# A change to a kernel

A Trainium2 kernel in raw Bass. Each change is traced through the code before it is run; then its result is given, and at the end why.

## The inputs

From the reference program:

~~~python
kernel_name = 'mk_adj_resnorm_d1_adj_r2_b0c785'
_drawn_inputs = setup_inputs
def setup_inputs(seed: int=0):
    np.random.seed(seed)
    _w = jnp.asarray
    def _rec_inputs():
        import jax
        import jax.numpy as jnp
        _gk = jax.random.key(seed)
        x = -0.0005207 + 1.001 * jax.random.normal(jax.random.fold_in(_gk, 1), (4096, 128), jnp.float32)
        _a = jax.random.bernoulli(jax.random.fold_in(_gk, 2), 0.00390625, (4096, 4096))
        _a = jnp.logical_or(_a, jnp.swapaxes(_a, -1, -2))
        _a = jnp.logical_or(_a, jnp.eye(4096, dtype=bool))
        adj = _a.astype(jnp.int32)
        return (x, adj)
    x, adj = _rec_inputs()
    def _L0_gnn_setup():
        import jax, jax.numpy as jnp
        import numpy as np
        N = 4096
        IN_CH = 128
        HID = 128
        NEG_INF = -1000000000.0
        key = jax.random.key(seed)
        ks = jax.random.split(key, 7)
        inlayer = jax.random.normal(ks[0], (N, IN_CH), dtype=jnp.float32)
        adj_mat = jax.random.randint(ks[1], (N, N), 0, 2, dtype=jnp.int32)
        s0 = (6.0 / (IN_CH + HID)) ** 0.5
        s1 = (6.0 / (HID + 1)) ** 0.5
        W = jax.random.uniform(ks[2], (HID, IN_CH), jnp.float32, -s0, s0)
        w1 = jax.random.uniform(ks[3], (1, HID), jnp.float32, -s1, s1)
        b1 = jax.random.uniform(ks[4], (1,), jnp.float32, -s1, s1)
        w2 = jax.random.uniform(ks[5], (1, HID), jnp.float32, -s1, s1)
        b2 = jax.random.uniform(ks[6], (1,), jnp.float32, -s1, s1)
        return {'inlayer': inlayer, 'adj_mat': adj_mat, 'W': W, 'w1': w1, 'b1': b1, 'w2': w2, 'b2': b2}
    _L0_gnn_all = _L0_gnn_setup()
    _L0_gnn_in = {k: v for k, v in _L0_gnn_all.items() if k in ('W', 'w1', 'b1', 'w2', 'b2')}
    del _L0_gnn_all
    return {'x': x, 'adj': adj, 'L0_gnn_W': _L0_gnn_in['W'], 'L0_gnn_w1': _L0_gnn_in['w1'], 'L0_gnn_b1': _L0_gnn_in['b1'], 'L0_gnn_w2': _L0_gnn_in['w2'], 'L0_gnn_b2': _L0_gnn_in['b2']}
def setup_inputs(seed=0):
    import zlib
    import numpy as np
    out = dict(_drawn_inputs(seed))
    spreads = {}
    factors = {}
    for name, (base, spread) in spreads.items():
        noise = np.random.default_rng([zlib.crc32(name.encode()), seed]).standard_normal(out[name].shape)
        drawn = base * np.exp(spread * noise) if base else spread * noise
        out[name] = jnp.asarray(drawn.astype(out[name].dtype))
    for name, factor in factors.items():
        out[name] = (out[name] * factor).astype(out[name].dtype)
    return out
~~~

## The kernel

This version passes the check below. Parts that the changes do not touch are left out, as marked.

~~~python
from contextlib import ExitStack
import concourse.bass as bass
from concourse import mybir
ALU = mybir.AluOpType
ACT = mybir.ActivationFunctionType
F32 = mybir.dt.float32
F16 = mybir.dt.float16
BF16 = mybir.dt.bfloat16
FP8 = mybir.dt.float8e5
I32 = mybir.dt.int32
U32 = mybir.dt.uint32
I8 = mybir.dt.int8
AX_X = mybir.AxisListType.X
P = 128
SQ = 32
NEG_SLOPE = 0.01
NEG_INF = 1.0e9
EPS = 1.0e-5
SCALE = 64.0
LOW = 2048.0
TINY = 2.0 ** -60
F2_SPAN = 13.8
F_ABS = 31.0
X_MAX = 510.0
X_MIN = 0.25
EDGE = -68.0
MINUS = 0x3C3C3C3C
PLUS = 0x80808080
def gat_kernel(nc, x, adj, W, w1, b1, w2, b2, out):
    N, D = x.shape
    NT = N // P
    QT = 4
    NQ = NT // QT
    A = P // SQ
    JA = N // A
    NK = JA // SQ
    KB = 4
    NB = NK // KB
    G = P // SQ
    DV = D + 1
    BCH = 4
    CN = NK // BCH
    NXB = NK // KB
    TB = G * JA
    adj_v = adj.rearrange("(t s g) (a c) -> t a s g c", s=SQ, g=G, a=A)
    x_cols = x.rearrange("(a b r k) d -> a r b (k d)", a=A, b=NB, r=SQ)
    x_g = x.rearrange("(t s g) d -> g s t d", s=SQ, g=G)
    out_g = out.rearrange("(q c s g) d -> q g s c d", c=QT, s=SQ, g=G)
    adj_g = adj.rearrange("(t s g) j -> t g s j", s=SQ, g=G)
    with ExitStack() as ctx:
        def sb(name, shape, dt):
            return ctx.enter_context(nc.sbuf_tensor(name, shape, dt))
        def sem(name):
            return ctx.enter_context(nc.semaphore(name))
# ... lines 55 to 60 left out
        xn = sb("xn", [P, NT, D], F32)
# ... lines 62 to 66 left out
        ybuf = post.rearrange("p s m c d -> p (s m c d)")[:, 0:NK * D].rearrange("p (h n d) -> p h n d", h=BCH, n=CN)
# ... lines 68 to 76 left out
        b12 = sb("b12", [P, 2], F32)
# ... lines 78 to 80 left out
        same = sb("same", [P, P], F32)
# ... lines 82 to 85 left out
        wrow = sb("wrow", [2, P], F32)
        f1s = sb("f1s", [P, A, NK], F32)
        alike = sb("alike", [P, P], F32)
        nf1l = sb("nf1l", [P, A * NK], F32)
        f1n = sb("f1n", [P, NT], F32)
# ... lines 91 to 94 left out
        gst = sb("gst", [P, 4], F32)
        rng = sb("rng", [P, 4], F32)
        flag = sb("flag", [P, 1], I32)
        nF2 = sb("nF2", [P, 1], F32)
        be = sb("be", [P, NK], F32)
        de = sb("de", [P, NK], F32)
        cs = sb("cs", [P, 2, NK], F32)
        gsum = sb("gsum", [P, NT], F32)
        mrow = sb("mrow", [P, NT], F32)
        ea = sb("ea", [P, 2, NT], F32)
# ... lines 105 to 107 left out
        xeps = sb("xeps", [P, DV], F32)
# ... lines 109 to 113 left out
        mhalf = sb("mhalf", [P, QT], F32)
# ... lines 115 to 120 left out
        ps = ctx.enter_context(nc.psum_tensor("ps", [P, 8, 512], F32))
        STAT_BANK = (3, 7)
        FIRST = 3
        w_in = sem("w_in")
        w12_in = sem("w12_in")
        b12_in = sem("b12_in")
        xl_in = [sem(f"xl_in{i}") for i in range(BCH)]
        xn_in = sem("xn_in")
        nat_in = [sem(f"nat_in{i}") for i in range(QT)]
        ident_zero = sem("ident_zero")
        same_step = sem("same_step")
# ... lines 132 to 144 left out
        f1_made = sem("f1_made")
        f1s_ready = sem("f1s_ready")
        alike_ready = sem("alike_ready")
        nf1_made = sem("nf1_made")
        nf1l_ready = sem("nf1l_ready")
        f1n_ready = sem("f1n_ready")
# ... lines 151 to 154 left out
        diag_ready = sem("diag_ready")
        gst_made = sem("gst_made")
        gst_ready = sem("gst_ready")
        nF2_ready = sem("nF2_ready")
        rng_step = sem("rng_step")
        exp_ready = sem("exp_ready")
        cs_ready = [sem(f"cs_ready{m}") for m in range(2)]
        den_hi = [sem(f"den_hi{m}") for m in range(2)]
        den_ready = [sem(f"den_ready{m}") for m in range(2)]
        rows_ready = sem("rows_ready")
        row_step = sem("row_step")
        ea_ready = sem("ea_ready")
        y_ready = [sem(f"y_ready{m}") for m in range(2)]
        hi_ready = [sem(f"hi_ready{m}") for m in range(2)]
        table_ready = [sem(f"table_ready{m}") for m in range(2)]
        xt1_ready = sem("xt1_ready")
        xsum_made = sem("xsum_made")
        xeps_ready = sem("xeps_ready")
        sign_ready = sem("sign_ready")
        cast_done = sem("cast_done")
        comb_done = sem("comb_done")
        turn_done = sem("turn_done")
        plus_ready = sem("plus_ready")
        sums_made = sem("sums_made")
        sums_out = sem("sums_out")
# ... lines 180 to 195 left out
        flag_ready = sem("flag_ready")
# ... lines 197 to 208 left out
        steps_begun = {e.engine: sem(f"steps_begun_{n}") for n, e in
                       (("sp", nc.sync), ("pe", nc.tensor), ("dve", nc.vector), ("pool", nc.gpsimd))}
        def xl_chunk(h):
            return xl.rearrange("p (n d) -> p n d", n=NK)[:, h * CN:(h + 1) * CN, :]
        def xv_chunk(h):
            return xv.rearrange("p (n d) -> p n d", n=NK)[:, h * CN:(h + 1) * CN, :]
        v2_rows = vsb[:, None, 0:D].to_broadcast([P, CN, D])
        EARLY = 4
        AHEAD = 3
        block = ctx.enter_context(nc.Block())
        def fast(eng):
            eng.wait_ge(flag_ready, 1)
            return eng.value_load(flag[0:1, 0:1], min_val=0, max_val=1)
        def apart(eng):
            eng.sem_inc(steps_begun[eng.engine], 1)
        def load_x(eng, a, h):
            bs = slice(h * NB // BCH, (h + 1) * NB // BCH)
            eng.dma_start(xl[a * SQ:(a + 1) * SQ, :].rearrange("r (b n) -> r b n", b=NB)[:, bs],
                          x_cols[a][:, bs]).then_inc(xl_in[h], 16)
        def load_part(eng, t, c, a):
            dst = nat[a * SQ:(a + 1) * SQ, c, :].rearrange("s (g c) -> s g c", g=G)
            eng.dma_start(dst, adj_v[t, a]).then_inc(nat_in[c], 16)
        def load_rows(eng, g0):
            eng.wait_ge(f1_made, 2)
            for g in range(g0, g0 + 2):
                eng.dma_start(xn[g * SQ:(g + 1) * SQ, :, :], x_g[g]).then_inc(xn_in, 16)
        @block.sync
        def _(sp):
            def load_near(t, c):
                for a in range(A // 2):
                    load_part(sp, t, c, a)
            def load_tile(q, c):
                sp.wait_ge(cast_done, QT * q + c - QT + 1)
                apart(sp)
                load_near(QT * q + c, c)
            sp.dma_start(wsb[0:P // 2, :], W[0:P // 2, :]).then_inc(w_in, 16)
            for a in range(A // 2):
                load_x(sp, a, 0)
            for h in range(1, BCH):
                for a in range(A // 2):
                    load_x(sp, a, h)
            for t in range(QT):
                load_near(t, t)
            for c in range(AHEAD):
                load_tile(1, c)
                if c == 1:
                    load_rows(sp, 0)
            go = fast(sp)
            with sp.If(go):
                def load_quad(q, first=0):
                    for c in range(first, QT):
                        load_tile(q, c)
                load_quad(1, first=AHEAD)
                load_quad(2)
                load_quad(3)
                with sp.Fori(2, NQ // 2) as turn:
                    load_quad(2 * turn)
                    load_quad(2 * turn + 1)
                sp.wait_ge(out_ready, NQ - 1)
                for g in range(G):
                    sp.dma_start(out_g[NQ - 2, g], ybt[g * SQ:(g + 1) * SQ, 0]).then_inc(last_stored, 16)
                for c in range(QT):
                    sp.wait_ge(last_ready, c + 1)
                    for g in range(G):
                        sp.dma_start(out_g[NQ - 1, g][:, c],
                                     post[g * SQ:(g + 1) * SQ, 1, 0, c, 0:D]).then_inc(last_stored, 16)
                sp.wait_ge(out_stored[0], 16 * G * (NQ // 2 - 1))
                sp.wait_ge(out_stored[1], 16 * G * (NQ // 2 - 1))
                sp.wait_ge(last_stored, 16 * G * (QT + 1))
            with sp.Else():
                for c in range(QT):
                    sp.wait_ge(nat_in[c], 16 * A * (2 if c < AHEAD else 1))
                sp.wait_ge(cast_done, EARLY)
                with sp.Fori(0, NQ) as q:
                    for c in range(QT):
                        for g in range(G):
                            sp.dma_start(nat[g * SQ:(g + 1) * SQ, 0, :], adj_g[QT * q + c, g]).then_inc(g_adj_in, 16)
                        sp.wait_ge(g_out_ready, QT * q + c + 1)
                        apart(sp)
                        for g in range(G):
                            sp.dma_start(out_g[q, g][:, c],
                                         ybt[g * SQ:(g + 1) * SQ, 1, 0, :]).then_inc(g_stored, 16)
                        sp.wait_ge(g_stored, 16 * G * (QT * q + c + 1))
                        apart(sp)
            sp.nop()
        @block.gpsimd
        def _(pool):
            pool.dma_start(b12[:, 0:1], b1.partition_broadcast(P)).then_inc(b12_in, 16)
            pool.dma_start(b12[:, 1:2], b2.partition_broadcast(P)).then_inc(b12_in, 16)
            pool.memset(ident[:, :], 0.0).then_inc(ident_zero, 1)
            pool.memset(same[:, :], 1.0).then_inc(same_step, 1)
            pool.memset(ones[:, :], 1.0)
            pool.memset(mhalf[:, :], -0.5)
            pool.memset(xeps[:, D:DV], LOW * TINY)
            pool.wait_ge(ident_zero, 1)
            pool.affine_select(out=ident[:, :], in_=ident[:, :], compare_op=ALU.not_equal, fill=1.0,
                               base=0, pattern=[[-1, P]], channel_multiplier=1).then_inc(consts_ready, 1)
            pool.wait_ge(same_step, 1)
            pool.affine_select(out=same[:, :], in_=same[:, :], compare_op=ALU.is_ge, fill=0.0, base=0,
                               pattern=[[-SQ, A], [0, SQ]], channel_multiplier=1).then_inc(same_step, 1)
            pool.wait_ge(same_step, 2)
            pool.affine_select(out=same[:, :], in_=same[:, :], compare_op=ALU.is_ge, fill=0.0, base=SQ - 1,
                               pattern=[[SQ, A], [0, SQ]], channel_multiplier=-1).then_inc(consts_ready, 1)
            go = fast(pool)
            with pool.If(go):
                def rows(q, s):
                    pool.wait_ge(mv_ready, q + 1)
                    apart(pool)
                    pool.tensor_scalar(nmr[:, s], mv[:, s, :, 0], -1.0, None, ALU.mult)
                    pool.tensor_scalar(vpe[:, :], mv[:, s, :, 1], EPS, None, ALU.add).then_inc(pool_step, 1)
                    pool.wait_ge(pool_step, 2 * q + 1)
                    pool.tensor_tensor(rstd[:, s], vpe[:, :], mhalf[:, :], ALU.pow).then_inc(pool_step, 1)
                    pool.wait_ge(pool_step, 2 * q + 2)
                    pool.tensor_tensor(nmr[:, s], nmr[:, s], rstd[:, s], ALU.mult).then_inc(rstd_ready, 1)
                def store(q, s):
                    pool.wait_ge(out_ready, q + 1)
                    apart(pool)
                    for g in range(G):
                        pool.dma_start(out_g[q, g], ybt[g * SQ:(g + 1) * SQ, s]).then_inc(out_stored[s], 16)
                rows(0, 0)
                with pool.Fori(1, NQ // 2) as turn:
                    rows(2 * turn - 1, 1)
                    store(2 * turn - 2, 0)
                    rows(2 * turn, 0)
                    store(2 * turn - 1, 1)
                for c in range(QT):
                    pool.wait_ge(last_var_ready, c + 1)
                    pool.tensor_tensor(rstd_l[:, c:c + 1], vpe_l[:, c:c + 1], mhalf[:, 0:1],
                                       ALU.pow).then_inc(last_rstd_ready, 1)
            with pool.Else():
                with pool.Fori(0, NT) as t:
                    pool.wait_ge(mv_ready, t + 1)
                    apart(pool)
                    pool.tensor_scalar(vpe[:, 0:1], mv[:, 0, 0, 1:2], EPS, None, ALU.add).then_inc(pool_step, 1)
                    pool.wait_ge(pool_step, t + 1)
                    pool.tensor_tensor(rstd[:, 0, 0:1], vpe[:, 0:1], mhalf[:, 0:1], ALU.pow).then_inc(g_rstd, 1)
            pool.nop()
        @block.scalar
        def _(act):
            act.dma_start(wrow[0:1, :], w1).then_inc(w12_in, 16)
            act.dma_start(wrow[1:2, :], w2).then_inc(w12_in, 16)
            act.dma_start(wsb[P // 2:P, :], W[P // 2:P, :]).then_inc(w_in, 16)
            for h in range(BCH):
                for a in range(A // 2, A):
                    load_x(act, a, h)
            def load_far(t, c):
                for a in range(A // 2, A):
                    load_part(act, t, c, a)
            def signs(t, c, between=None):
                for g in range(G):
                    ins = act.activation(sgn[:, c, g * JA:(g + 1) * JA], f2b[:, :], ACT.Sign,
                                         bias=nf1l[:, bass.ds(G * t + g, 1)], scale=-1.0)
                    if g == 1 and between:
                        between()
                ins.then_inc(sign_ready, 1)
            def xT_out(b):
                act.wait_ge(x_turned, b + 1)
                act.activation(xT[:, b * 512:(b + 1) * 512], ps[:, 4 + b % 2, :], ACT.Copy,
                               accum_out=xt8[:, b:b + 1]).then_inc(xT_ready, 1)
            def f2_sums(n0, n1):
                act.wait_ge(xv_ready, 1)
                for n in range(n0, n1):
                    ins = act.activation(junk[:, n * D:(n + 1) * D], xv[:, n * D:(n + 1) * D], ACT.Copy, accum_out=f2raw[:, n:n + 1])
                ins.then_inc(f2raw_act, 1)
            def square(h):
                act.wait_ge(xl_in[h], 16 * A)
                if h == 0:
                    act.wait_ge(f2raw_act, 2)
                else:
                    act.wait_ge(squares_ready, h)
                act.activation(junk[:, :], xl[:, h * CN * D:(h + 1) * CN * D], ACT.Square,
                               accum_out=squares[:, h:h + 1]).then_inc(squares_ready, 1)
            def scales(m, src):
                act.wait_ge(exp_ready, 2 - m)
                act.activation(cs[:, m, :], src[:, :], ACT.Copy, scale=SCALE * LOW).then_inc(cs_ready[m], 1)
                act.activation(btv[m][:, :, D], src[:, :], ACT.Copy, scale=SCALE).then_inc(den_hi[m], 1)
            def split_x(m, h):
                act.wait_ge(y_ready[m], h + 1)
                act.activation(btv[m][:, h * CN:(h + 1) * CN, 0:D], ybuf[:, h], ACT.Copy,
                               scale=1.0 / LOW).then_inc(hi_ready[m], 1)
            act.wait_ge(consts_ready, 1)
            act.activation(ac[:, 0, 0:1], ones[:, 0:1], ACT.Copy)
            for t in range(QT):
                load_far(t, t)
            xT_out(0)
            f2_sums(0, 4)
            xT_out(1)
            f2_sums(4, 8)
            xT_out(2)
            square(0)
            xT_out(3)
            act.wait_ge(f2l_ready, 1)
            act.activation(de[:, :], f2l[:, :], ACT.Exp, scale=NEG_SLOPE).then_inc(exp_ready, 1)
            scales(1, de)
            xT_out(4)
            act.wait_ge(nF2_ready, 1)
            act.activation(be[:, :], f2l[:, :], ACT.Exp, bias=nF2[:, 0:1]).then_inc(exp_ready, 1)
            scales(0, be)
            act.wait_ge(f2b_ready, 1)
            act.wait_ge(nf1l_ready, 1)
            signs(0, 0, between=lambda: xT_out(5))
            xT_out(6)
            split_x(1, 0)
            xT_out(7)
            split_x(1, 1)
            act.wait_ge(cast_done, 1)
            load_far(QT, 0)
            split_x(1, 2)
            signs(1, 1, between=lambda: split_x(1, 3))
            square(1)
            signs(2, 2, between=lambda: square(2))
            square(3)
            act.wait_ge(cast_done, 2)
            load_far(QT + 1, 1)
            load_rows(act, 2)
            act.wait_ge(nf1l_ready, 2)
            split_x(0, 0)
            split_x(0, 1)
            act.wait_ge(cast_done, 3)
            load_far(QT + 2, 2)
            signs(3, 3, between=lambda: split_x(0, 2))
            split_x(0, 3)
            act.wait_ge(ea_ready, 1)
            act.activation(ac[:, :, :], ea[:, :, :], ACT.Exp).then_inc(rows_ready, 1)
            act.wait_ge(rows_ready, 1)
            act.activation(ac[:, 0, :], ac[:, 0, :], ACT.Copy, scale=0.5).then_inc(rows_ready, 1)
            go = fast(act)
            with act.If(go):
                def ahead(q, c, n, loaded=False):
                    t, slot = QT * q + c + n, (c + n) % QT
                    act.wait_ge(comb_done, t - QT + 1)
                    if not loaded:
                        load_far(t, slot)
                    signs(t, slot)
                def evacuate(q, s, c):
                    act.wait_ge(sums_made, QT * q + c + 1)
                    if c == 0 and not (isinstance(q, int) and q < 2):
                        act.wait_ge(total_ready, q - 1)
                    for m in range(2):
                        ins = act.activation(post[:, s, m, c, :], ps[:, 2 * c + m, 0:2 * DV], ACT.Copy,
                                             scale=ac[:, m, bass.ds(QT * q + c, 1)])
                    ins.then_inc(sums_out, 1)
                def normalise(q, s):
                    act.wait_ge(rstd_ready, q + 1)
                    for c in range(QT):
                        ins = act.activation(ybt[:, s, c, :], ybt[:, s, c, :], ACT.Identity,
                                             bias=nmr[:, s, c:c + 1], scale=rstd[:, s, c:c + 1])
                    ins.then_inc(out_ready, 1)
                LEAD = 6
                def quad(q, s, leads=(LEAD,) * QT):
                    for c in range(QT):
                        if c < len(leads):
                            ahead(q, c, leads[c])
                        evacuate(q, s, c)
                        if c == 3 and not (isinstance(q, int) and q < 1):
                            normalise(q - 1, 1 - s)
# ... lines 465 to 492 left out
        def _(dve):
            def xv_product(h):
                dve.wait_ge(xl_in[h], 16 * A)
                dve.tensor_tensor(xv_chunk(h), xl_chunk(h), v2_rows, ALU.mult).then_inc(xv_ready, 1)
            def f2_sum(h):
                dve.wait_ge(xv_ready, h + 1)
                dve.tensor_reduce(f2raw[:, h * CN:(h + 1) * CN], xv_chunk(h), AX_X, ALU.add).then_inc(f2raw_ready, 1)
            def f2_rows():
                dve.transpose(f2b.rearrange("p (b r k) -> p b k r", r=SQ, k=KB),
                              f2l.rearrange("p (b k o) -> p b k o", k=KB, o=1).to_broadcast([P, NB, KB, SQ])
                              ).then_inc(f2b_ready, 1)
            def spread_f1(part, n0, n1, bank, at):
                w = n1 - n0
                dve.wait_ge(f1_made, part + 1)
                dve.scalar_tensor_tensor(out=f1s[:, :, n0:n1],
                                         in0=ps[:, bank, None, at:at + w].to_broadcast([P, A, w]),
                                         scalar=b12[:, 0:1],
                                         in1=same.rearrange("p (a s) -> p a s", a=A)[:, :, 0:1].to_broadcast([P, A, w]),
                                         op0=ALU.add, op1=ALU.mult).then_inc(f1s_ready, 1)
            def stat_max(j, c0, c1):
                w = c1 - c0
                dve.wait_ge(stat_turned, j + 1)
                dve.tensor_reduce(stmax[0:w, j:j + 1], ps[0:w, STAT_BANK[j], P:2 * P], AX_X,
                                  ALU.max).then_inc(stmax_ready, 1)
                dve.wait_ge(stmax_ready, j + 1)
                dve.tensor_scalar(stdiag[0:w, c0:c1], ident[0:w, 0:w], stmax[0:w, j:j + 1], None,
                                  ALU.mult).then_inc(diag_ready, 1)
            def stat_out(j, c0, c1):
                dve.wait_ge(gst_made, j + 1)
                dve.tensor_copy(gst[:, c0:c1], ps[:, STAT_BANK[j], 64 + c0:64 + c1]).then_inc(gst_ready, 1)
                dve.wait_ge(gst_ready, j + 1)
            def scale_x(m, h):
                part = slice(h * CN, (h + 1) * CN)
                dve.tensor_tensor(ybuf[:, h], xl_chunk(h), cs[:, m, part, None].to_broadcast([P, CN, D]),
                                  ALU.mult).then_inc(y_ready[m], 1)
            def low_x(m, h):
                part = slice(h * CN, (h + 1) * CN)
                dve.wait_ge(hi_ready[m], h + 1)
                dve.scalar_tensor_tensor(out=btv[m][:, part, DV:DV + D], in0=btv[m][:, part, 0:D], scalar=-LOW,
                                         in1=ybuf[:, h], op0=ALU.mult, op1=ALU.add).then_inc(table_ready[m], 1)
            def low_den(m):
                dve.wait_ge(den_hi[m], 1)
                dve.scalar_tensor_tensor(out=btv[m][:, :, DV + D], in0=btv[m][:, :, D], scalar=-LOW, in1=cs[:, m, :],
                                         op0=ALU.mult, op1=ALU.add).then_inc(den_ready[m], 1)
            def cast(t, c, q):
                dve.wait_ge(nat_in[c], 16 * A * (q + 1))
                dve.tensor_scalar(mn[:, c % 2], nat[:, c], 0, EDGE, ALU.is_gt, ALU.mult).then_inc(cast_done, 1)
            def combine(t, c):
                dve.wait_ge(cast_done, t + 1)
                dve.wait_ge(sign_ready, t + 1)
                dve.scalar_tensor_tensor(out=mn_w[c % 2], in0=sgn_w[c], scalar=MINUS, in1=mn_w[c % 2],
                                         op0=ALU.bitwise_xor, op1=ALU.bitwise_and).then_inc(comb_done, 1)
            def turn(t, c):
                dve.wait_ge(comb_done, t + 1)
                if not (isinstance(t, int) and t < QT):
                    dve.wait_ge(sums_made, t - QT + 1)
                dve.transpose(turned[c].rearrange("p (b g s) -> p g b s", b=NB, g=G),
                              mn_w[c % 2].rearrange("p (g b r) -> p g b r", g=G, b=NB)).then_inc(turn_done, 1)
            def plus(t, c):
                dve.wait_ge(turn_done, t + 1)
                dve.tensor_scalar(plus_w[c], turned[c], PLUS, 1, ALU.bitwise_and,
                                  ALU.logical_shift_right).then_inc(plus_ready, 1)
            dve.wait_ge(consts_ready, 1)
            dve.tensor_reduce(pick[:, :], ident.rearrange("p (a r) -> p r a", a=A), AX_X,
                              ALU.add).then_inc(pick_ready, 1)
            dve.wait_ge(pick_ready, 1)
            dve.tensor_scalar(alike.rearrange("p (c s) -> p c s", c=A), pick[:, None, :].to_broadcast([P, A, SQ]),
                              -1.0, None, ALU.mult).then_inc(alike_ready, 1)
            dve.wait_ge(w12_made, 1)
            dve.tensor_copy(w12[:, :], ps[:, 6, 256:258]).then_inc(w12_ready, 1)
            dve.wait_ge(v_made, 1)
            dve.tensor_copy(vsb[:, :], ps[:, 6, 0:D + 2]).then_inc(vsb_ready, 1)
            dve.wait_ge(vsb_ready, 1)
            xv_product(0)
# ... lines 567 to 571 left out
            f2_sum(3)
            dve.wait_ge(f2raw_ready, BCH - 1)
            dve.wait_ge(f2raw_act, 2)
            dve.wait_ge(b12_in, 32)
            dve.tensor_scalar(f2l[:, :], f2raw[:, :], b12[:, 1:2], None, ALU.add).then_inc(f2l_ready, 1)
            dve.wait_ge(f2l_ready, 1)
            dve.tensor_reduce(stat[:, 0:1], f2l[:, :], AX_X, ALU.max)
# ... lines 579 to 583 left out
            stat_out(0, 0, 2)
            dve.tensor_scalar(nF2[:, :], gst[:, 0:1], -1.0, None, ALU.mult).then_inc(nF2_ready, 1)
            dve.wait_ge(nf1_made, 1)
            dve.tensor_copy(nf1l[:, 0:FIRST * KB], ps[:, 6, 384:384 + FIRST * KB]).then_inc(nf1l_ready, 1)
            dve.wait_ge(cs_ready[1], 1)
            scale_x(1, 0)
            cast(0, 0, 0)
            low_den(1)
            scale_x(1, 1)
            combine(0, 0)
            low_x(1, 0)
            turn(0, 0)
            scale_x(1, 2)
            low_x(1, 1)
            scale_x(1, 3)
            low_x(1, 2)
            spread_f1(1, FIRST * KB, NK, 7, 0)
            dve.wait_ge(xT_ready, NB)
            dve.tensor_reduce(xt1[:, :], xt8[:, :], AX_X, ALU.add).then_inc(xt1_ready, 1)
            low_x(1, 3)
            cast(1, 1, 0)
            dve.wait_ge(nf1_made, 2)
            for g in range(G):
                rows = slice(g * SQ, (g + 1) * SQ)
                dve.tensor_scalar(f1n[rows, :], ps[rows, 6, 128:256].rearrange("p (t g) -> p t g", g=G)[:, :, g], -1.0,
                                  None, ALU.mult).then_inc(f1n_ready, 1)
            dve.tensor_copy(nf1l[:, FIRST * KB:], ps[:, 6, 128 + FIRST * KB:256]).then_inc(nf1l_ready, 1)
            combine(1, 1)
            dve.wait_ge(xsum_made, 1)
            dve.tensor_scalar(xeps[:, 0:D], ps[:, 0, 0:D], LOW * TINY / N, None, ALU.mult).then_inc(xeps_ready, 1)
            turn(1, 1)
            dve.wait_ge(f1n_ready, G)
            dve.tensor_reduce(stat[:, 2:3], f1n[:, :], AX_X, ALU.max, apply_absolute_value=True)
            cast(2, 2, 0)
            dve.wait_ge(squares_ready, BCH)
            dve.tensor_reduce(stat[:, 3:4], squares[:, :], AX_X, ALU.add).then_inc(stat_ready, 1)
            combine(2, 2)
            dve.wait_ge(cs_ready[0], 1)
            low_den(0)
            scale_x(0, 0)
            stat_max(1, 2, 4)
            scale_x(0, 1)
            dve.wait_ge(y_ready[0], 2)
            turn(2, 2)
            plus(0, 0)
            low_x(0, 0)
            stat_out(1, 2, 4)
            plus(1, 1)
            dve.tensor_tensor(rng[:, 0:1], gst[:, 0:1], gst[:, 1:2], ALU.add).then_inc(rng_step, 1)
            dve.scalar_tensor_tensor(out=rng[:, 1:2], in0=gst[:, 0:1], scalar=gst[:, 1:2], in1=gst[:, 2:3],
                                     op0=ALU.max, op1=ALU.add).then_inc(rng_step, 1)
            low_x(0, 1)
            dve.wait_ge(rng_step, 2)
            dve.tensor_scalar(rng[:, 2:3], rng[:, 0:1], F2_SPAN, None, ALU.is_le).then_inc(rng_step, 1)
            dve.tensor_scalar(gsum[:, :], f1n[:, :], gst[:, 0:1], None, ALU.add).then_inc(row_step, 1)
            scale_x(0, 2)
            dve.wait_ge(rng_step, 3)
            dve.scalar_tensor_tensor(out=rng[:, 3:4], in0=rng[:, 1:2], scalar=F_ABS, in1=rng[:, 2:3],
                                     op0=ALU.is_le, op1=ALU.mult).then_inc(rng_step, 1)
            dve.wait_ge(row_step, 1)
            dve.scalar_tensor_tensor(out=mrow[:, :], in0=gsum[:, :], scalar=NEG_SLOPE, in1=gsum[:, :],
                                     op0=ALU.mult, op1=ALU.max).then_inc(row_step, 1)
            scale_x(0, 3)
            dve.wait_ge(rng_step, 4)
            dve.scalar_tensor_tensor(out=rng[:, 0:1], in0=gst[:, 3:4], scalar=X_MAX ** 2, in1=rng[:, 3:4],
                                     op0=ALU.is_le, op1=ALU.mult).then_inc(rng_step, 1)
            dve.wait_ge(row_step, 2)
            dve.tensor_tensor(ea[:, 0, :], gsum[:, :], mrow[:, :], ALU.subtract)
            dve.scalar_tensor_tensor(out=ea[:, 1, :], in0=f1n[:, :], scalar=NEG_SLOPE, in1=mrow[:, :],
                                     op0=ALU.mult, op1=ALU.subtract).then_inc(ea_ready, 1)
            plus(2, 2)
            dve.wait_ge(rng_step, 5)
            dve.scalar_tensor_tensor(out=flag[:, :], in0=gst[:, 3:4], scalar=X_MIN ** 2 * NK * D, in1=rng[:, 0:1],
                                     op0=ALU.is_ge, op1=ALU.mult).then_inc(flag_ready, 1)
            low_x(0, 2)
            cast(3, 3, 0)
            combine(3, 3)
            dve.wait_ge(y_ready[0], BCH)
            turn(3, 3)
            low_x(0, 3)
            plus(3, 3)
            go = fast(dve)
            with dve.If(go):
                def pair(u, q, h):
                    for t, c in [(2 * u + i, 2 * h + i) for i in range(2)]:
                        cast(t, c, q)
                        combine(t, c)
                        turn(t, c)
                        plus(t, c)
                def moments(q, s):
                    if isinstance(q, int) and q == 0:
                        dve.wait_ge(xn_in, 16 * G)
                        dve.wait_ge(xeps_ready, 1)
                    dve.wait_ge(sums_out, QT * (q + 1))
                    dve.tensor_tensor(post[:, s, 0], post[:, s, 0], post[:, s, 1], ALU.add).then_inc(sums_added, 1)
                    dve.wait_ge(sums_added, q + 1)
                    dve.tensor_tensor(post[:, s, 1, :, 0:DV], post[:, s, 0, :, DV:2 * DV],
                                      xeps[:, None, :].to_broadcast([P, QT, DV]), ALU.add).then_inc(low_lifted, 1)
                    dve.wait_ge(low_lifted, q + 1)
                    dve.scalar_tensor_tensor(out=ntot[:, :, :], in0=post[:, s, 1, :, 0:DV], scalar=1.0 / LOW,
                                             in1=post[:, s, 0, :, 0:DV], op0=ALU.mult,
                                             op1=ALU.add).then_inc(total_ready, 1)
                    dve.wait_ge(total_ready, q + 1)
                    dve.reciprocal(rec[:, :], ntot[:, :, D]).then_inc(rec_ready, 1)
# ... lines 688 to 691 left out
                    for c in range(QT):
                        dve.scalar_tensor_tensor(out=ybt[:, s, c, :], in0=ntot[:, c, 0:D], scalar=rec[:, c:c + 1],
                                                 in1=xn[:, bass.ds(QT * q + c, 1), :].rearrange("p o d -> p (o d)"),
                                                 op0=ALU.mult, op1=ALU.add).then_inc(y_done, 1)
                    dve.wait_ge(y_done, QT * (q + 1))
                    for c in range(QT):
# ... lines 698 to 700 left out
                    for c in range(QT):
                        ins = dve.bn_aggr(mv[:, s, c, :], bns[:, s, c, :])
                    ins.then_inc(mv_ready, 1)
                def quad(q, s):
                    pair(2 * q, q, 0)
                    moments(q - 2, s)
                    pair(2 * q + 1, q, 1)
# ... lines 708 to 715 left out
                TAIL = 7
                def finish(c):
                    t = QT * q + c
                    done = TAIL * c
                    def step(ins):
                        nonlocal done
                        done += 1
                        ins.then_inc(last_step, 1)
                        dve.wait_ge(last_step, done)
                    dve.wait_ge(sums_out, t + 1)
# ... lines 726 to 735 left out
                    dve.tensor_scalar(vpe_l[:, c:c + 1], mv[:, s, c, 1:2], EPS, None,
                                      ALU.add).then_inc(last_var_ready, 1)
                def normalise(c):
                    dve.wait_ge(last_rstd_ready, c + 1)
                    rows = post[:, s, 0, c, 0:D]
                    dve.tensor_scalar(rows, rows, mv[:, s, c, 0:1], rstd_l[:, c:c + 1],
                                      ALU.subtract, ALU.mult).then_inc(last_ready, 1)
                moments(NQ - 2, 0)
                dve.wait_ge(rstd_ready, NQ - 2)
# ... lines 745 to 749 left out
            with dve.Else():
# ... lines 751 to 756 left out
                for j in range(2 * A):
                    dve.wait_ge(g_f2_made, j + 1)
                    dve.tensor_copy(f2r[:, j * 512:(j + 1) * 512].rearrange("p (t g s) -> p t g s", g=G, s=SQ),
                                    ps[:, j % 2, :].rearrange("p (t s g) -> p t g s", g=G, s=SQ)).then_inc(g_f2_ready, 1)
                dve.wait_ge(g_f2_ready, 2 * A)
                dve.wait_ge(xn_in, 16 * G)
                STEPS = 7
                with dve.Fori(0, NT) as t:
                    dve.tensor_scalar(z, f2r, f1n[:, bass.ds(t, 1)], None, ALU.add).then_inc(g_step, 1)
                    dve.wait_ge(g_step, STEPS * t + 1)
                    dve.scalar_tensor_tensor(out=z, in0=z, scalar=NEG_SLOPE, in1=z, op0=ALU.mult,
# ... lines 768 to 798 left out
            def turn_stats(j, c0, c1):
                pe.wait_ge(stat_ready, j + 1)
                pe.transpose(ps[0:c1 - c0, STAT_BANK[j], P:2 * P], stat[:, c0:c1],
                             ident[:, :]).then_inc(stat_turned, 1)
            def widen_stats(j, c0, c1):
                pe.wait_ge(diag_ready, j + 1)
                pe.matmul(ps[:, STAT_BANK[j], 64 + c0:64 + c1], ones[0:c1 - c0, :], stdiag[0:c1 - c0, c0:c1],
                          start=True, stop=True).then_inc(gst_made, 1)
            def turn_x(b):
                pe.wait_ge(xl_in[b // 2], 16 * A)
                if b >= 2:
                    pe.wait_ge(xT_ready, b - 1)
                for k in range(KB):
                    n = b * KB + k
                    ins = pe.transpose(ps[:, 4 + b % 2, k * P:(k + 1) * P], xl[:, n * D:(n + 1) * D], ident[:, :])
                ins.then_inc(x_turned, 1)
            def f1_columns(b):
                pe.wait_ge(xT_ready, b + 1)
                for k in range(KB):
                    n = b * KB + k
                    bank, at = (6, 256 + n) if b < FIRST else (7, n - FIRST * KB)
                    ins = pe.matmul(ps[:, bank, at:at + 1], xT[:, n * P:(n + 1) * P], vsb[:, D:D + 1],
                                    start=True, stop=True)
                if b in (FIRST - 1, NB - 1):
                    ins.then_inc(f1_made, 1)
# ... lines 824 to 853 left out
            def edge_sums(c, m, n0=0, n1=NK):
                for n in range(n0, n1):
                    ins = pe.matmul(ps[:, 2 * c + m, 0:2 * DV], mask_f[c][m][:, n // KB, n % KB, :], btv[m][:, n, :],
                                    start=(n == 0), stop=(n == NK - 1))
                return ins
            def chunk_sums(t, m, h):
                pe.wait_ge(table_ready[m], h + 1)
                return edge_sums(t, m, h * CN, (h + 1) * CN)
            def plus_sums(h, tiles):
                for t in tiles:
                    pe.wait_ge(plus_ready, t + 1)
                    ins = chunk_sums(t, 0, h)
                    if h == BCH - 1:
                        ins.then_inc(sums_made, 1)
# ... lines 868 to 904 left out
                def tile(t, c):
                    pe.wait_ge(sums_out, t - QT + 1)
                    pe.wait_ge(turn_done, t + 1)
                    apart(pe)
                    edge_sums(c, 1)
                    pe.wait_ge(plus_ready, t + 1)
                    apart(pe)
                    edge_sums(c, 0).then_inc(sums_made, 1)
# ... lines 913 to 941 left out
_INS = ["x", "adj", "L0_gnn_W", "L0_gnn_w1", "L0_gnn_b1", "L0_gnn_w2", "L0_gnn_b2"]
def kernel(**inputs):
# ... lines 944 to 948 left out
    for name in _INS:
        a = np.ascontiguousarray(inputs[name])
        arrays[f"in_{name}"] = a
        args.append(nc.dram_tensor(f"in_{name}", a.shape, mybir.dt.from_np(a.dtype), kind="ExternalInput").ap())
    out = nc.dram_tensor("out", inputs["x"].shape, F32, kind="ExternalOutput").ap()
# ... lines 954 to 957 left out
~~~

## The check

Each version is built for the chip and then run in the instruction-level simulator with its race detector on. The run must end, and the outputs must be finite and agree with the reference within bounds. A version can fail by a data race, a semaphore race, a deadlock, NaN or inf, wrong values, a read of memory that it has not written, or a refusal by the build. The simulator fills memory that was never written with NaN and refuses most reads of bytes that still belong to an earlier tile. The race detector takes semaphore waits and drains, with what follows from them, as order. Queue order serves between TensorE's matmuls and transposes, except in the row-tile case below; on another engine it does not order a compute instruction's write after an earlier compute instruction's read, whatever the distance. It also counts as data races, when nothing orders them, two engines on one PSUM bank and 32-partition quadrant, reads included; two matmuls from different row tiles of one tiling mode into one bank and quadrant; and two Pool instructions in which different Q7 cores both read or both write the same 16 partitions, the cores being counted from each operand's start partition. A wait on an engine's compute instruction covers its earlier compute instructions. Most reads of SBUF or PSUM bytes last written under another tensor's name are refused, padding included.

## Change 1, to the kernel above

~~~diff
--- before.py
+++ after.py
@@ -164,6 +164,7 @@
         rows_ready = sem("rows_ready")
         row_step = sem("row_step")
         ea_ready = sem("ea_ready")
+        y_act = sem("y_act")
         y_ready = [sem(f"y_ready{m}") for m in range(2)]
         hi_ready = [sem(f"hi_ready{m}") for m in range(2)]
         table_ready = [sem(f"table_ready{m}") for m in range(2)]
@@ -228,10 +229,6 @@
         def load_part(eng, t, c, a):
             dst = nat[a * SQ:(a + 1) * SQ, c, :].rearrange("s (g c) -> s g c", g=G)
             eng.dma_start(dst, adj_v[t, a]).then_inc(nat_in[c], 16)
-        def load_rows(eng, g0):
-            eng.wait_ge(f1_made, 2)
-            for g in range(g0, g0 + 2):
-                eng.dma_start(xn[g * SQ:(g + 1) * SQ, :, :], x_g[g]).then_inc(xn_in, 16)
         @block.sync
         def _(sp):
             def load_near(t, c):
@@ -247,12 +244,11 @@
             for h in range(1, BCH):
                 for a in range(A // 2):
                     load_x(sp, a, h)
+            sp.wait_ge(xl_in[2], 16 * A // 2)
             for t in range(QT):
                 load_near(t, t)
             for c in range(AHEAD):
                 load_tile(1, c)
-                if c == 1:
-                    load_rows(sp, 0)
             go = fast(sp)
             with sp.If(go):
                 def load_quad(q, first=0):
@@ -293,22 +289,54 @@
             sp.nop()
         @block.gpsimd
         def _(pool):
-            pool.dma_start(b12[:, 0:1], b1.partition_broadcast(P)).then_inc(b12_in, 16)
-            pool.dma_start(b12[:, 1:2], b2.partition_broadcast(P)).then_inc(b12_in, 16)
             pool.memset(ident[:, :], 0.0).then_inc(ident_zero, 1)
-            pool.memset(same[:, :], 1.0).then_inc(same_step, 1)
+            pool.dma_start(wrow[0:1, :], w1).then_inc(w12_in, 16)
+            pool.dma_start(wrow[1:2, :], w2).then_inc(w12_in, 16)
             pool.memset(ones[:, :], 1.0)
-            pool.memset(mhalf[:, :], -0.5)
-            pool.memset(xeps[:, D:DV], LOW * TINY)
             pool.wait_ge(ident_zero, 1)
             pool.affine_select(out=ident[:, :], in_=ident[:, :], compare_op=ALU.not_equal, fill=1.0,
                                base=0, pattern=[[-1, P]], channel_multiplier=1).then_inc(consts_ready, 1)
+            pool.dma_start(b12[:, 0:1], b1.partition_broadcast(P)).then_inc(b12_in, 16)
+            pool.dma_start(b12[:, 1:2], b2.partition_broadcast(P)).then_inc(b12_in, 16)
+            pool.memset(same[:, :], 1.0).then_inc(same_step, 1)
+            pool.memset(mhalf[:, :], -0.5)
+            pool.memset(xeps[:, D:DV], LOW * TINY)
             pool.wait_ge(same_step, 1)
             pool.affine_select(out=same[:, :], in_=same[:, :], compare_op=ALU.is_ge, fill=0.0, base=0,
                                pattern=[[-SQ, A], [0, SQ]], channel_multiplier=1).then_inc(same_step, 1)
             pool.wait_ge(same_step, 2)
             pool.affine_select(out=same[:, :], in_=same[:, :], compare_op=ALU.is_ge, fill=0.0, base=SQ - 1,
                                pattern=[[SQ, A], [0, SQ]], channel_multiplier=-1).then_inc(consts_ready, 1)
+            pool.wait_ge(f1_made, 2)
+            pool.wait_ge(cast_done, 3)
+            for g in range(G):
+                pool.dma_start(xn[g * SQ:(g + 1) * SQ, :, :], x_g[g]).then_inc(xn_in, 16)
+            pool.wait_ge(f1n_ready, G)
+            pool.wait_ge(gst_ready, 2)
+            pool.tensor_scalar(gsum[:, :], f1n[:, :], gst[:, 0:1], None, ALU.add).then_inc(row_step, 1)
+            pool.tensor_scalar(ea[:, 1, :], f1n[:, :], NEG_SLOPE, None, ALU.mult).then_inc(row_step, 1)
+            pool.wait_ge(row_step, 2)
+            pool.tensor_scalar(mrow[:, :], gsum[:, :], 0.0, NEG_SLOPE, ALU.min, ALU.mult).then_inc(row_step, 1)
+            pool.tensor_scalar(ea[:, 0, :], gsum[:, :], 0.0, None, ALU.max).then_inc(row_step, 1)
+            pool.wait_ge(row_step, 4)
+            pool.tensor_tensor(mrow[:, :], mrow[:, :], ea[:, 0, :], ALU.add).then_inc(row_step, 1)
+            pool.wait_ge(row_step, 5)
+            pool.tensor_tensor(ea[:, 0, :], gsum[:, :], mrow[:, :], ALU.subtract)
+            pool.tensor_tensor(ea[:, 1, :], ea[:, 1, :], mrow[:, :], ALU.subtract).then_inc(ea_ready, 1)
+            pool.tensor_tensor(rng[:, 0:1], gst[:, 0:1], gst[:, 1:2], ALU.add).then_inc(rng_step, 1)
+            pool.tensor_scalar(rng[:, 1:2], gst[:, 0:1], gst[:, 1:2], None, ALU.max).then_inc(rng_step, 1)
+            pool.wait_ge(rng_step, 2)
+            pool.tensor_tensor(rng[:, 1:2], rng[:, 1:2], gst[:, 2:3], ALU.add).then_inc(rng_step, 1)
+            pool.tensor_scalar(rng[:, 0:1], rng[:, 0:1], F2_SPAN, None, ALU.is_le).then_inc(rng_step, 1)
+            pool.tensor_scalar(rng[:, 2:3], gst[:, 3:4], X_MAX ** 2, None, ALU.is_le).then_inc(rng_step, 1)
+            pool.tensor_scalar(rng[:, 3:4], gst[:, 3:4], X_MIN ** 2 * NK * D, None, ALU.is_ge).then_inc(rng_step, 1)
+            pool.wait_ge(rng_step, 6)
+            pool.tensor_scalar(rng[:, 1:2], rng[:, 1:2], F_ABS, None, ALU.is_le).then_inc(rng_step, 1)
+            pool.tensor_tensor(rng[:, 2:3], rng[:, 2:3], rng[:, 3:4], ALU.mult).then_inc(rng_step, 1)
+            pool.wait_ge(rng_step, 8)
+            pool.tensor_tensor(rng[:, 0:1], rng[:, 0:1], rng[:, 1:2], ALU.mult).then_inc(rng_step, 1)
+            pool.wait_ge(rng_step, 9)
+            pool.tensor_scalar(flag[:, :], rng[:, 0:1], rng[:, 2:3], None, ALU.mult).then_inc(flag_ready, 1)
             go = fast(pool)
             with pool.If(go):
                 def rows(q, s):
@@ -345,8 +373,6 @@
             pool.nop()
         @block.scalar
         def _(act):
-            act.dma_start(wrow[0:1, :], w1).then_inc(w12_in, 16)
-            act.dma_start(wrow[1:2, :], w2).then_inc(w12_in, 16)
             act.dma_start(wsb[P // 2:P, :], W[P // 2:P, :]).then_inc(w_in, 16)
             for h in range(BCH):
                 for a in range(A // 2, A):
@@ -382,21 +408,43 @@
                 act.wait_ge(exp_ready, 2 - m)
                 act.activation(cs[:, m, :], src[:, :], ACT.Copy, scale=SCALE * LOW).then_inc(cs_ready[m], 1)
                 act.activation(btv[m][:, :, D], src[:, :], ACT.Copy, scale=SCALE).then_inc(den_hi[m], 1)
+            def scale_act(h):
+                act.wait_ge(cs_ready[0], 1)
+                act.wait_ge(table_ready[1], h + 1)
+                for i in range(CN):
+                    ins = act.activation(ybuf[:, h, i], xl_chunk(h)[:, i], ACT.Copy,
+                                         scale=cs[:, 0, h * CN + i:h * CN + i + 1])
+                ins.then_inc(y_act, 1)
+            def rows_out():
+                act.wait_ge(nf1_made, 2)
+                for g in range(G):
+                    rows = slice(g * SQ, (g + 1) * SQ)
+                    act.activation(f1n[rows, :], ps[rows, 6, 128:256].rearrange("p (t g) -> p t g", g=G)[:, :, g],
+                                   ACT.Copy, scale=-1.0).then_inc(f1n_ready, 1)
+                act.activation(nf1l[:, FIRST * KB:], ps[:, 6, 128 + FIRST * KB:256], ACT.Copy).then_inc(nf1l_ready, 1)
+                act.wait_ge(xsum_made, 1)
+                act.activation(xeps[:, 0:D], ps[:, 0, 0:D], ACT.Copy, scale=LOW * TINY / N).then_inc(xeps_ready, 1)
             def split_x(m, h):
-                act.wait_ge(y_ready[m], h + 1)
+                if m == 0 and h >= 2:
+                    act.wait_ge(y_act, h - 1)
+                else:
+                    act.wait_ge(y_ready[m], h + 1)
                 act.activation(btv[m][:, h * CN:(h + 1) * CN, 0:D], ybuf[:, h], ACT.Copy,
                                scale=1.0 / LOW).then_inc(hi_ready[m], 1)
             act.wait_ge(consts_ready, 1)
             act.activation(ac[:, 0, 0:1], ones[:, 0:1], ACT.Copy)
-            for t in range(QT):
-                load_far(t, t)
             xT_out(0)
+            load_far(0, 0)
             f2_sums(0, 4)
             xT_out(1)
             f2_sums(4, 8)
             xT_out(2)
             square(0)
+            load_far(1, 1)
             xT_out(3)
+            load_far(2, 2)
+            square(1)
+            square(2)
             act.wait_ge(f2l_ready, 1)
             act.activation(de[:, :], f2l[:, :], ACT.Exp, scale=NEG_SLOPE).then_inc(exp_ready, 1)
             scales(1, de)
@@ -407,6 +455,7 @@
             act.wait_ge(f2b_ready, 1)
             act.wait_ge(nf1l_ready, 1)
             signs(0, 0, between=lambda: xT_out(5))
+            load_far(3, 3)
             xT_out(6)
             split_x(1, 0)
             xT_out(7)
@@ -415,18 +464,20 @@
             load_far(QT, 0)
             split_x(1, 2)
             signs(1, 1, between=lambda: split_x(1, 3))
-            square(1)
-            signs(2, 2, between=lambda: square(2))
+            rows_out()
+            def next_tile():
+                act.wait_ge(cast_done, 2)
+                load_far(QT + 1, 1)
+            signs(2, 2, between=next_tile)
             square(3)
-            act.wait_ge(cast_done, 2)
-            load_far(QT + 1, 1)
-            load_rows(act, 2)
             act.wait_ge(nf1l_ready, 2)
-            split_x(0, 0)
-            split_x(0, 1)
+            signs(3, 3, between=lambda: split_x(0, 0))
             act.wait_ge(cast_done, 3)
             load_far(QT + 2, 2)
-            signs(3, 3, between=lambda: split_x(0, 2))
+            split_x(0, 1)
+            scale_act(2)
+            split_x(0, 2)
+            scale_act(3)
             split_x(0, 3)
             act.wait_ge(ea_ready, 1)
             act.activation(ac[:, :, :], ea[:, :, :], ACT.Exp).then_inc(rows_ready, 1)
@@ -602,22 +653,14 @@
             dve.tensor_reduce(xt1[:, :], xt8[:, :], AX_X, ALU.add).then_inc(xt1_ready, 1)
             low_x(1, 3)
             cast(1, 1, 0)
-            dve.wait_ge(nf1_made, 2)
-            for g in range(G):
-                rows = slice(g * SQ, (g + 1) * SQ)
-                dve.tensor_scalar(f1n[rows, :], ps[rows, 6, 128:256].rearrange("p (t g) -> p t g", g=G)[:, :, g], -1.0,
-                                  None, ALU.mult).then_inc(f1n_ready, 1)
-            dve.tensor_copy(nf1l[:, FIRST * KB:], ps[:, 6, 128 + FIRST * KB:256]).then_inc(nf1l_ready, 1)
             combine(1, 1)
-            dve.wait_ge(xsum_made, 1)
-            dve.tensor_scalar(xeps[:, 0:D], ps[:, 0, 0:D], LOW * TINY / N, None, ALU.mult).then_inc(xeps_ready, 1)
             turn(1, 1)
+            cast(2, 2, 0)
             dve.wait_ge(f1n_ready, G)
             dve.tensor_reduce(stat[:, 2:3], f1n[:, :], AX_X, ALU.max, apply_absolute_value=True)
-            cast(2, 2, 0)
+            combine(2, 2)
             dve.wait_ge(squares_ready, BCH)
             dve.tensor_reduce(stat[:, 3:4], squares[:, :], AX_X, ALU.add).then_inc(stat_ready, 1)
-            combine(2, 2)
             dve.wait_ge(cs_ready[0], 1)
             low_den(0)
             scale_x(0, 0)
@@ -629,36 +672,12 @@
             low_x(0, 0)
             stat_out(1, 2, 4)
             plus(1, 1)
-            dve.tensor_tensor(rng[:, 0:1], gst[:, 0:1], gst[:, 1:2], ALU.add).then_inc(rng_step, 1)
-            dve.scalar_tensor_tensor(out=rng[:, 1:2], in0=gst[:, 0:1], scalar=gst[:, 1:2], in1=gst[:, 2:3],
-                                     op0=ALU.max, op1=ALU.add).then_inc(rng_step, 1)
             low_x(0, 1)
-            dve.wait_ge(rng_step, 2)
-            dve.tensor_scalar(rng[:, 2:3], rng[:, 0:1], F2_SPAN, None, ALU.is_le).then_inc(rng_step, 1)
-            dve.tensor_scalar(gsum[:, :], f1n[:, :], gst[:, 0:1], None, ALU.add).then_inc(row_step, 1)
-            scale_x(0, 2)
-            dve.wait_ge(rng_step, 3)
-            dve.scalar_tensor_tensor(out=rng[:, 3:4], in0=rng[:, 1:2], scalar=F_ABS, in1=rng[:, 2:3],
-                                     op0=ALU.is_le, op1=ALU.mult).then_inc(rng_step, 1)
-            dve.wait_ge(row_step, 1)
-            dve.scalar_tensor_tensor(out=mrow[:, :], in0=gsum[:, :], scalar=NEG_SLOPE, in1=gsum[:, :],
-                                     op0=ALU.mult, op1=ALU.max).then_inc(row_step, 1)
-            scale_x(0, 3)
-            dve.wait_ge(rng_step, 4)
-            dve.scalar_tensor_tensor(out=rng[:, 0:1], in0=gst[:, 3:4], scalar=X_MAX ** 2, in1=rng[:, 3:4],
-                                     op0=ALU.is_le, op1=ALU.mult).then_inc(rng_step, 1)
-            dve.wait_ge(row_step, 2)
-            dve.tensor_tensor(ea[:, 0, :], gsum[:, :], mrow[:, :], ALU.subtract)
-            dve.scalar_tensor_tensor(out=ea[:, 1, :], in0=f1n[:, :], scalar=NEG_SLOPE, in1=mrow[:, :],
-                                     op0=ALU.mult, op1=ALU.subtract).then_inc(ea_ready, 1)
             plus(2, 2)
-            dve.wait_ge(rng_step, 5)
-            dve.scalar_tensor_tensor(out=flag[:, :], in0=gst[:, 3:4], scalar=X_MIN ** 2 * NK * D, in1=rng[:, 0:1],
-                                     op0=ALU.is_ge, op1=ALU.mult).then_inc(flag_ready, 1)
             low_x(0, 2)
             cast(3, 3, 0)
             combine(3, 3)
-            dve.wait_ge(y_ready[0], BCH)
+            dve.wait_ge(y_act, 2)
             turn(3, 3)
             low_x(0, 3)
             plus(3, 3)
~~~

### Trace

1. The hunks in order.
- New semaphore `y_act`.
- `load_rows` is removed, with its SP and ScalarE calls (`xn`, `xn_in`, `f1_made`).
- SP gains `sp.wait_ge(xl_in[2], 16 * A // 2)` before the `load_near` loop.
- Pool prologue is reordered; the `wrow` loads move from ScalarE to Pool (`w12_in`).
- Pool takes the four `xn` loads, the `gsum`/`mrow`/`ea` chain (`row_step`, `ea_ready`) and the `rng`/`flag` chain (`rng_step`, `flag_ready`).
- ScalarE gains `scale_act` (`ybuf`, `y_act`) and `rows_out` (PSUM banks 6 and 0, `f1n`, `nf1l`, `xeps`); `split_x(0, 2..3)` waits on `y_act`.
- ScalarE order: `load_far(0..3)` spread out, `square(1)`, `square(2)` earlier, `rows_out()` after `signs(1, 1)`.
- VectorE loses those blocks; `y_ready[0] >= BCH` becomes `y_act >= 2`.

2. The new SP wait. `A = 128 // 32 = 4`, so `16 * A // 2` is `64 // 2 = 32`. Who increments `xl_in[2]`? `load_x` ends in `.then_inc(xl_in[h], 16)`. SP issues it for `a = 0, 1`; ScalarE issues it for `a = 2, 3`. Four DMAs, total 64. Every other printed wait on `xl_in` uses `16 * A` = 64: `xv_product`, `square`, `turn_x`.

3. Is 32 met by one fixed set of increments? ScalarE issues `wsb`, then its `load_x` loop, with no wait before them; SP does likewise. No semaphore orders ScalarE's two h = 2 loads against SP's two. The value 32 is reached by SP a=0 plus SP a=1, by ScalarE a=2 plus a=3, or by one of each. The Trainium skill, "DMA: Bandwidth & Descriptors", states that each DMA engine posts its own +1, that completion is not FIFO per issuing engine, and that DMAs in flight on one semaphore can fill each other's count. So partial counts of all four also make 32.

4. Does data depend on it? What follows is `load_near(t, t)` into `nat` slots 0 to 3, first writes with no read of `xl`. The wait only paces the loads, so no data race comes of it. It remains a wait that different increments meet, which the check lists as a semaphore race, and the four unordered increments exist on every schedule. It sits at the start of SP's stream, before any compute on `x`.

5. Pool prologue. `memset(ones)` still precedes the first `affine_select`, whose increment makes `consts_ready` 1; a wait on it covers the earlier memset. `consts_ready` keeps its order: `ident` first, `same` second. `w12_in` still receives 2 x 16, `b12_in` 32 (`dve.wait_ge(b12_in, 32)`). The consumer of `w12_in` is left out. The memsets of `mhalf` and `xeps[:, D:DV]` precede the Pool instruction that raises `flag_ready`, and all readers printed sit behind `fast`.

6. `xn` loads. Pool waits `f1_made >= 2` as `load_rows` did, plus `cast_done >= 3`. Four DMAs give 64 = `16 * G`, the value VectorE waits for. Cycle? `cast(2, 2, 0)` needs `nat_in[2] >= 64`: `load_far(2, 2)` follows `xT_out(3)` and needs nothing from Pool's later code. `cast_done` comes from VectorE alone, in order 1, 2, 3.

7. `row_step` on Pool. `gsum` gives 1, `ea[:, 1]` gives 2, wait 2. `mrow = 0.01 * min(g, 0)` gives 3, `ea[:, 0] = max(g, 0)` gives 4, wait 4. The sum gives 5, which equals `max(0.01 g, g)`. Wait 5 orders the rewrite of `ea[:, 0]` after its read. `ea[:, 1] = 0.01 f1n - mrow` as before. Inputs are covered by `f1n_ready >= G` and `gst_ready >= 2`; `stat_out(1, 2, 4)` gives the second count. All operands are SBUF and start at partition 0.

8. `rng_step`. Counts 1, 2, wait 2; 3 to 6, wait 6; 7, 8, wait 8; 9, wait 9; `flag`. Each in-place rewrite follows a wait covering the column's last reader: `rng[:, 1:2]` at 7 after wait 6, `rng[:, 0:1]` at 9 after wait 8. The product holds the same four conditions. One open point: `pool.tensor_scalar(flag[:, :], rng[:, 0:1], rng[:, 2:3], None, ALU.mult)` writes I32 from fp32 on Pool, and `max`, `min`, `is_le` run there too. The Trainium skill does not say whether the build accepts these, so a refusal is possible and not shown.

9. `rows_out` and PSUM bank 6. ScalarE reads bank 6 after `nf1_made >= 2`. VectorE's last printed read of bank 6 is the `nf1l[:, 0:FIRST * KB]` copy, which ScalarE covers with `act.wait_ge(nf1l_ready, 1)`; that wait also orders the two engines' increments of `nf1l_ready`. `f1_columns` writes bank 6 only for `b < FIRST`. The read of bank 0 follows `xsum_made >= 1`. TensorE's later `edge_sums(0, 0)` writes bank 0 behind `table_ready[0]`, which follows `hi_ready[0]` from `split_x(0, 0)`, issued after `rows_out` on ScalarE; a wait on it covers the earlier read. The TensorE schedule itself is left out.

10. `signs` and `nf1l`. `FIRST * KB = 12`. Tiles 0 to 2 read columns 0 to 11; tile 3 reads 12 to 15 after `nf1l_ready >= 2`. Cycle through `rows_out`? `xsum_made` needs `xt1`, reduced before `low_x(1, 3)`, and `f1n_ready` is awaited by VectorE only after `cast(2, 2, 0)`. `combine(2, 2)` needs `sign_ready >= 3`, from `signs(2, 2)` right after `rows_out`, whose `cast_done >= 2` is already met.

11. `scale_act`. `CN = 8`. For h = 2 it waits `table_ready[1] >= 3`, so `low_x(1, 2)` has read `ybuf[:, 2]`; that instruction waited `hi_ready[1] >= 3`, covering `split_x(1, 2)`'s read. h = 3 waits for 4. `split_x(0, 2)` waits `y_act >= 1`, `split_x(0, 3)` waits 2. `low_x(0, 2)` reads `ybuf` after `hi_ready[0] >= 3`. `turn(3, 3)` waits `y_act >= 2`, covering the last reads of `xl`; `scale_x(0, 0..1)` are covered by `y_ready[0] >= 2`. `cast(3, 3, 0)` gets `load_far(3, 3)` early.

12. `junk`. `square(1)` waits `squares_ready >= 1`, `square(2)` 2, `square(3)` 3; each write follows the previous. `load_far(QT + 1, 1)` and `load_far(QT + 2, 2)` keep `cast_done >= 2` and `>= 3`. The removed VectorE waits (`nf1_made`, `xsum_made`, `rng_step`, `row_step`) leave with their readers; `moments` still waits `xeps_ready`.

13. Weighing. The moved compute closes on printed waits in steps 6 to 12, with step 8's legality question unresolved. The fault shown by printed lines is step 3: `xl_in[2] >= 32` against four unordered DMAs from two queues, present on every schedule and met in the first loads. The forecast is a semaphore race on `xl_in[2]`; a build refusal on Pool would come earlier but is only possible.

Verdict before the run: it fails with a semaphore race (chance of passing: 14 in 100).

### Result

The version failed with a semaphore race.

~~~text
SemaphoreRace: SP (I-62) waits for semaphore $105 xl_in2 >= 32, which can be met by SP (I-57) (incremented it to 16), Activation (I-692) (incremented it to 32) and also by SP (I-58) (incremented it to 48), Activation (I-693) (incremented it to 64): on hardware the wait may pass after either.
~~~

## Trying a fix

Step 3 found it. The message's SP I-57 and I-58 are the SP half of the four `xl_in[2]` loads, and Activation I-692 and I-693 are the other half. `sp.wait_ge(xl_in[2], 16 * A // 2)` asks for 32 of 64. Only the full 64 names one set.

~~~diff
--- before.py
+++ after.py
@@ -245,5 +245,5 @@
                 for a in range(A // 2):
                     load_x(sp, a, h)
-            sp.wait_ge(xl_in[2], 16 * A // 2)
+            sp.wait_ge(xl_in[2], 16 * A)
             for t in range(QT):
                 load_near(t, t)
~~~

With `16 * A` the wait needs 64, the sum of all four increments, so no other set can meet it. It still holds back the `nat` loads. ScalarE issues its two loads before any wait of its own, so no cycle arises. The build already passed, which settles the doubt about the Pool operations. What remains is a second fault further on, in the moved PSUM reads or among left-out aliases of `junk`, `xl` and `ybuf`; the printed waits cover what is visible. Chance of passing: 80 in 100.

The patched version passed the check.

The run confirms that `xl_in[2] >= 64` ends the ambiguity and that the moved code passes with it; the patched version was not run on a chip. The patch cures the fault and keeps the pacing. It gives up the start of SP's `nat` loads at half the count, since they now also wait for ScalarE's two loads. A separate semaphore for SP's own h = 2 pair would be another place to mend.

## Why change 1 failed

The deciding rule is the check's: a wait that different sets of increments can meet is refused, whatever data follows it. The kernel before the change had no wait in front of `load_near(t, t)`, and its printed waits on `xl_in` ask for all four loads. In the printed code an early pass on a chip would shift timing only, since `load_near` reads no `xl`; the allocation of `nat` is left out.

The trace in hindsight. Two clauses are not supported. Step 4 places the wait before any compute on `x`, but it follows nine DMAs on SP, and nothing printed orders `turn_x(0)` or `xv_product(0)`, whose wait on the loads is `xl_in[0] >= 64`, after it. Step 10 calls `cast_done >= 2` already met after `rows_out`, but VectorE issues `cast(1, 1, 0)` after the `xt1` reduction, and no printed wait puts it before the end of `rows_out`. There is still no cycle through that wait, since `split_x(1, 3)` and `load_far(1, 1)`, which `low_x(1, 3)` and `cast(1, 1, 0)` need, are issued on ScalarE before `rows_out`. Steps 2 and 3 hold and decided the case. Step 8's doubt about the build accepting the Pool operations and the I32 `flag` write is settled: the version built, and the patched version passed. That pass also supports steps 5 to 12, in the simulator only. Step 4's "first writes" to `nat` rested on a left-out allocation, step 5 on the left-out consumer of `w12_in`, steps 9 and 10 on the left-out TensorE schedule.

To carry over. When a change adds a wait on a semaphore that several in-flight DMAs increment, list every `then_inc` on it across all issuing queues. Check that every increment that the wait does not count is ordered after the wait or after the increments that it counts. The four loads here have no such order, so the value had to be their full total. Half the total of such unordered loads does not select one queue's loads, even when the wait only paces later DMAs.
